# A change to a kernel

A Trainium2 kernel in raw Bass. Each change is traced through the code before it is run; then its result is given, and at the end why.

## The inputs

From the reference program:

~~~python
kernel_name = 'mk_audio_tower_d2_tok_audfeat768_r4_dc8526'
~~~

The reference program's inputs, by name, type and shape:

~~~text
x: float32 [16, 750, 192]
L0_tok_gamma: float32 [192]
L0_tok_beta: float32 [192]
L0_tok_w: float32 [192]
L0_tok_b: float32 [1]
L0_attn_log_lambda: float32 [192, 16]
L0_attn_Wd: float32 [192, 192]
L0_attn_bd: float32 [192]
L0_attn_WB: float32 [16, 192]
L0_attn_WC: float32 [16, 192]
L0_attn_Wout: float32 [192, 3072]
L0_attn_bout: float32 [192]
L0_ffn_gate_w: float32 [192, 16]
L0_ffn_gate_b: float32 [16]
L0_ffn_bias: float32 [16]
L0_ffn_Wu: float32 [16, 192, 128]
L0_ffn_bu: float32 [16, 128]
L0_ffn_Wg: float32 [16, 192, 128]
L0_ffn_bg: float32 [16, 128]
L0_ffn_Wd: float32 [16, 128, 192]
L0_ffn_bd: float32 [16, 192]
L0_ffn_sWu: float32 [192, 128]
L0_ffn_sbu: float32 [128]
L0_ffn_sWg: float32 [192, 128]
L0_ffn_sbg: float32 [128]
L0_ffn_sWd: float32 [128, 192]
L0_ffn_sbd: float32 [192]
L1_attn_w_qkv: float32 [576, 192]
L1_attn_b_qkv: float32 [576]
L1_attn_w_proj: float32 [192, 192]
L1_attn_b_proj: float32 [192]
L1_ffn_ln_w: float32 [192]
L1_ffn_w_router: float32 [192, 16]
L1_ffn_wi: float32 [16, 192, 768]
L1_ffn_wo: float32 [16, 768, 192]
~~~

## The kernel

This version passes the check below. Parts that the changes do not touch are left out, as marked.

~~~python
from contextlib import ExitStack
import concourse.bass as bass
from concourse import mybir
F32 = mybir.dt.float32
BF16 = mybir.dt.bfloat16
F32R = mybir.dt.float32r
I32 = mybir.dt.int32
U32 = mybir.dt.uint32
ALU = mybir.AluOpType
ACT = mybir.ActivationFunctionType
AX = mybir.AxisListType.X
NB, N_IN, D = 16, 750, 192
# ... lines 13 to 18 stand in the diff
def semaphores(nc, ctx, prefix):
    mine = []
    def sem(name):
        mine.append(nc.alloc_semaphore(prefix + name))
        return mine[-1]
# ... lines 24 to 28 left out
class Steps:
    def __init__(self, eng, sem, per=0, turn=0):
        self.eng, self.sem, self.base, self.n, self.per = eng, sem, turn * per, 0, per
    def after(self, ins):
        ins.then_inc(self.sem, 1)
        self.n += 1
        self.eng.wait_ge(self.sem, self.base + self.n)
# ... lines 36 to 38 left out
    def wait(self, back=0):
        if self.n > back:
            self.eng.wait_ge(self.sem, self.base + (self.n - back))
    def end(self):
        assert self.n == self.per, (self.n, self.per)
RSQRT_STEPS = 11
def rsqrt(nc, st, y, v, h):
    st.after(nc.vector.tensor_scalar(h.bitcast(I32), v.bitcast(I32), 1, None, ALU.logical_shift_right))
    st.after(nc.vector.tensor_scalar(y.bitcast(I32), h.bitcast(I32), -1.0, float(0x5F3759DF), ALU.mult, ALU.add))
    for _ in range(3):
        st.after(nc.vector.tensor_tensor(h, y, y, ALU.mult))
        st.after(nc.vector.scalar_tensor_tensor(h, h, -0.5, v, ALU.mult, ALU.mult))
        st.after(nc.vector.scalar_tensor_tensor(y, h, 1.5, y, ALU.add, ALU.mult))
def token_selection(nc, x, gamma, beta, w, b0, score_d, h0):
    P, G = 125, N_IN // 125
    R = 4
    PER_S, PER_R = 3 + RSQRT_STEPS + 3, (2 * G - 1) + 3
# ... lines 56 to 62 stand in the diff
        stats, mv = sb("stats", [P, G, 6]), sb("mv", [P, G, 2])
        dot, ve, rs, hh = (sb(n, [P, G]) for n in ("dot", "ve", "rs", "hh"))
        sc = sb("sc", [P, 2, G])
        srow = sb("srow", [P, 2, N_IN])
        earlier = sb("earlier", [P, G, N_IN], BF16)
# ... lines 68 to 73 left out
        s_x = [sem(f"s_x{k}") for k in range(R)]
# ... lines 75 to 80 left out
        s_go = sem("s_go")
# ... lines 82 to 84 left out
        def _(sp):
            for dst, src in ((gam, gamma), (bet, beta), (wr, w)):
                sp.dma_start(dst[:, :], src.rearrange("(a d) -> a d", a=1).broadcast_to([P, D])).then_inc(s_const, 16)
# ... lines 88 to 94 stand in the diff
            def body(b, i, k, left):
                act.wait_ge(s_score, b + 1)
                act.dma_start(score_d[b].rearrange("(p g) -> p g", p=P), sc[:, k % 2, :]).then_inc(s_scored, 16)
                act.wait_ge(s_scored, b * 16 + 16)
                act.wait_ge(s_ranked, at(b, 1, -1))
                act.dma_start(srow[:, k % 2, :], score_d[b].rearrange("(a n) -> a n", a=1).broadcast_to([P, N_IN]))\
                    .then_inc(s_row[k % 2], 16)
            turns(act, NB, R, body)
        @block.gpsimd
        def _(pool):
            pool.memset(earlier[:, :, :], 1.0).then_inc(s_mask0, 1)
            pool.wait_ge(s_mask0, 1)
            pool.affine_select(out=earlier[:, :, :], in_=earlier[:, :, :], compare_op=ALU.is_gt, fill=0.0,
                               base=0, pattern=[[1, G], [-1, N_IN]], channel_multiplier=G).then_inc(s_mask, 1)
            last_row = pool.to_reg(T - 1)
            def body(b, i, k, left):
                pool.wait_ge(s_dest, b + 1)
# ... lines 112 to 118 stand in the diff
                pool.wait_ge(s_kept[k], 16 * G * (NB // R))
        @block.vector
        def _(dve):
# ... lines 122 to 130 left out
            pre.after(v.memset(base[:, :], 0.0))
            dve.sem_inc(s_ranked, CREDIT)
# ... lines 133 to 139 stand in the diff
                    ins = v.bn_stats(stats[:, g, :], x3[:, g, :])
                st.after(ins)
                v.tensor_reduce(dot[:, :], prod[:, :].rearrange("p (g d) -> p g d", g=G), AX, ALU.add)
                for g in range(G):
                    ins = v.bn_aggr(mv[:, g, :], stats[:, g, :])
# ... lines 145 to 150 stand in the diff
                dve.wait_ge(s_scored, b * 16)
                v.tensor_scalar(sc[:, k % 2, :], hh[:, :], cst[:, 0:1], None, ALU.add).then_inc(s_score, 1)
                st.end()
# ... lines 154 to 182 left out
def at(turn, per, n):
    return turn * per + (CREDIT + n)
# ... lines 185 to 197 left out
def ssm(nc, h0, loglam, wd, bd, wb, wc, wout, bout, ct_d, h1):
    NS, NU, NA = 16, 24, 128
    NH = D - NA
# ... lines 201 to 211 stand in the diff
        sem = semaphores(nc, ctx, "b_")
# ... lines 213 to 217 left out
        wbcT = sb("wbcT", [KC, KT, 128])
        woutT = sb("woutT", [128, NU, D])
        ll, la, nlam = sb("ll", [128, NU]), sb("la", [128, NU]), sb("nlam", [128, NU])
# ... lines 221 to 232 stand in the diff
        bs = sb("bs", [96, 2, S], BF16)
        br, b2 = sb("br", [96, H0W]), sb("b2", [96, H0W], BF16)
        cs = sb("cs", [128, 2, S])
        cb = sb("cb", [128, 3, GU, S])
        ae, hs, ys = (sb(n, [128, RING, S]) for n in ("ae", "hs", "ys"))
        pB = ps("pB", [128, 2, 1024])
        pF = ps("pF", [128, 512])
        pA = ps("pA", [TP, 3, 512])
        s_w, s_id0, s_id, s_wT, s_wTc, s_lam, s_pre = (sem(n) for n in (
            "s_w", "s_id0", "s_id", "s_wT", "s_wTc", "s_lam", "s_pre"))
        s_h = [sem(f"s_h{k}") for k in range(2)]
# ... lines 244 to 253 stand in the diff
            for k in range(2):
                body(k, 0, k, k == 0, False)
            with eng.Fori(1, NB // 2 - 1) as i:
                for k in range(2):
                    body(i * 2 + k, i, k, False, False)
            for k in range(2):
                body(NB - 2 + k, NB // 2 - 1, k, False, k == 1)
        @block.sync
        def _(sp):
# ... lines 263 to 270 left out
                sp.dma_start(bdc[64 * t:64 * t + 64, 1:2], bd[NA:D].rearrange("(e a) -> e a", a=1)).then_inc(s_w, 16)
# ... lines 272 to 283 stand in the diff
                    sp.wait_ge(s["ys"], at(b, NU, (g - 2) * GU))
                    if g * GU < NS:
                        src = ct_d[b, g * GU:(g + 1) * GU, :].rearrange("(a n) l -> a (n l)", a=1)
                        sp.dma_start(cb[:, g % 3, :, :].rearrange("p n l -> p (n l)"),
                                     src.broadcast_to([128, GU * S])).then_inc(s_cb[g % 3], 16)
                    else:
                        j = g * GU - NS
                        for t in range(2):
                            src = ct_d[b, 2 * j:2 * j + 2 * GU, :].rearrange("(n t) l -> t n l", t=2)
                            sp.dma_start(cb[64 * t:64 * t + 64, g % 3, :, :],
# ... lines 294 to 303 stand in the diff
        def cb_count(g):
# ... lines 305 to 307 left out
        def _(pool):
# ... lines 309 to 316 left out
            for g in range(3):
# ... lines 318 to 321 left out
                pool.wait_ge(s_id, 2 + 2 * g)
# ... lines 323 to 334 stand in the diff
                        pool.wait_ge(s_cb[g % 3], b * CB_ALL[g % 3] + cb_count(g))
                    pool.wait_ge(s["hs"], at(b, NU, u + 1))
# ... lines 337 to 347 stand in the diff
            a_eng = nc.scalar
            a_eng.wait_ge(s["front"], at(b, FS, step + 1))
# ... lines 350 to 380 left out
        def front_act_late(b, i, k, step):
            if step >= 7:
# ... lines 383 to 385 left out
                a_eng.wait_ge(s["bR"], at(b, 2, half + 1))
                a_eng.activation(bs[32:64, k, lo:hi], br[32:64, 0:hi - lo], ACT.Copy)
                a_eng.activation(b2[64:96, 0:hi - lo], br[64:96, 0:hi - lo], ACT.Copy).then_inc(s["b2"], 1)
# ... lines 389 to 399 stand in the diff
            for n in ("faR", "b1", "b2", "ln", "ae", "xn"):
# ... lines 401 to 413 left out
            def body(b, i, k, first, last):
                for u in range(NU):
                    q = 0 if u < NS else 1
                    if u == 0:
                        act.wait_ge(s["delta"], at(b, 4, 4))
                    act.wait_ge(s["hs"], at(b, NU, u + 1 - RING))
                    act.activation(ae[:, u % RING, :], delta[:, k, q, :], ACT.Exp, scale=nlam[:, u:u + 1])\
# ... lines 421 to 432 stand in the diff
            if step == 0:
                pe.wait_ge(s["xn"], at(b, 1, 1))
            pe.wait_ge(s["faR"], at(b, FS, step))
# ... lines 436 to 452 left out
        def _(pe):
# ... lines 454 to 482 left out
            def spread(b, k, u):
                if u == 0:
                    pe.wait_ge(s["bs"], at(b, 2, 2))
                pe.wait_ge(s["hs"], at(b, NU, u + 1 - 2))
                for lo, hi in CUT:
                    ins = pe.matmul(pB[:, u % 2, OFF + lo:OFF + hi], sel[:, u, :], bs[:, k, lo:hi], start=True, stop=True)
# ... lines 489 to 497 stand in the diff
                ins.then_inc(s["wo"], 1)
            for u in range(2):
                spread(0, 0, u)
            def body(b, i, k, first, last):
                for u in range(NU):
# ... lines 503 to 506 left out
                    if u >= LAG or not first:
                        project(b, u - LAG)
                    if u in FRONT_AT and not last:
                        front_pe(b + 1, i + k, 1 - k, FRONT_AT[u])
# ... lines 511 to 532 stand in the diff
                q, half = (step - 3) // 2, (step - 3) % 2
                lo, hi = HALF[half]
                dve.wait_ge(s["ln"], at(b, 4, step - 2))
# ... lines 536 to 543 left out
        def front_dve_late(b, i, k, step):
            dve = nc.vector
            if step >= 7:
                half = step - 7
                lo, hi = HALF[half]
                dve.wait_ge(s["b2"], at(b, 2, half + 1))
                v.tensor_tensor(bs[64:96, k, lo:hi], br[64:96, 0:hi - lo], b2[64:96, 0:hi - lo],
                                ALU.subtract)\
                    .then_inc(s["bs"], 1)
# ... lines 553 to 561 stand in the diff
            for c in range(KT):
                ins = v.tensor_copy(wdT[:, c, D:256], pF[0:KC, 2 * c * KC + NA:(2 * c + 2) * KC])
# ... lines 564 to 585 left out
            def finish(b, i, k):
                dve.wait_ge(s["wo"], at(b, NU, NU))
                dve.wait_ge(s["hb"], at(b, 1, 1))
                dve.wait_ge(s_out[k], i * 16)
                for c in range(3):
                    n = 2 if c < 2 else 1
# ... lines 592 to 598 stand in the diff
                    dve.wait_ge(s["ae"], at(b, NU, u + 1))
                    dve.wait_ge(s["bm"], at(b, NU, u + 1))
                    dve.wait_ge(s["ys"], at(b, NU, u + 1 - RING))
                    v.tensor_tensor_scan(hs[:, u % RING, :], ae[:, u % RING, :], pB[:, u % 2, OFF:OFF + S], 0.0,
                                         ALU.mult, ALU.add).then_inc(s["hs"], 1)
# ... lines 604 to 617 stand in the diff
    E, HID, G = 16, 128, 8
    EA = E + 1
    CT, NC = 4, T // (4 * TP)
    N = CT * TP
    STAT_AT, LN_AT = {12: 0, 13: 1, 14: 2}, 15
    FRONT_AT = {0: 0, 1: 1, 2: 2, 11: 3}
    ROUTE_AT = {3: (0,), 4: (1,), 5: (2,), 6: (3,), 7: (4,), 8: (5,), 9: (6,), 10: (7, 8)}
    GROUPS = ((0, 5), (5, 9), (9, 13), (13, 17))
    FS = 5
    VP = 1 + 1 + RSQRT_STEPS + 1
    RP = 20
    HI, LO = 0, 1
    PARTS = ((HI, HI), (HI, LO), (LO, HI))
    KA, KB = 128, D - 128
# ... lines 632 to 636 left out
    with ExitStack() as ctx:
        sem = semaphores(nc, ctx, "cw_")
        shapes = [[128, EA, HID]] * 4 + [[HID, EA, D]]
        raw = [ctx.enter_context(nc.sbuf_tensor(f"cw_raw{n}", sh, F32)) for n, sh in enumerate(shapes)]
# ... lines 641 to 645 left out
        def _(sp):
# ... lines 647 to 649 left out
            for n, (we, ws) in enumerate(((wu, swu), (wg, swg))):
                for r in range(2):
                    into = raw[2 + n][r * KB:(r + 1) * KB, :, :]
# ... lines 653 to 668 left out
    with keep, ExitStack() as ctx:
        sb = lambda name, shape, dt=F32: ctx.enter_context(nc.sbuf_tensor("c_" + name, shape, dt))
        ps = lambda name, shape: ctx.enter_context(nc.psum_tensor("c_" + name, shape, F32))
        sem = semaphores(nc, ctx, "c_")
# ... lines 673 to 676 left out
        gw_s = sb("gw_s", [128, KT, E])
# ... lines 678 to 680 left out
        xn = sb("xn", [TP, CT, 2 * KA])
        stats, mv = sb("stats", [TP, CT, 6]), sb("mv", [TP, CT, 2])
        ve, rs, hh, nb_ = (sb(n, [TP, CT]) for n in ("ve", "rs", "hh", "nb"))
        xT = sb("xT", [128, 2, KT, N])
        xp = [sb(f"xp{p}", [128, 2, KT, N], F32R) for p in range(2)]
# ... lines 686 to 696 left out
        pD, pF = ps("pD", [TP, 2, 512]), ps("pF", [128, 512])
        s_w, s_id0, s_id, s_bn, s_bc, s_va, s_ro, s_go = (sem(n) for n in (
            "s_w", "s_id0", "s_id", "s_bn", "s_bc", "s_va", "s_ro", "s_go"))
        s_h = [sem(f"s_h{k}") for k in range(2)]
# ... lines 701 to 737 left out
            def body(c, i, k, last):
                if not last:
                    sp.wait_ge(s["xn1"], at(c, 1, 1))
                    sp.dma_start(h[:, k, :, :], tiles(h1, c + 2)).then_inc(s_h[k], 16)
                sp.wait_ge(s_out[k], i * 16)
                sp.dma_start(y[:, k, :, :], tiles(h1, c)).then_inc(s_y[k], 16)
                if last < 2:
                    weights(c + 1, range(len(GROUPS)))
                store(c, k)
# ... lines 747 to 751 left out
        def _(pool):
            pool.memset(ident[:, :], 0.0).then_inc(s_id0, 1)
# ... lines 754 to 759 stand in the diff
            pool.affine_select(out=tri[:, :, :], in_=tri[:, :, :], compare_op=ALU.is_ge, fill=1.0, base=0,
                               pattern=[[-1, E], [1, E]], channel_multiplier=0).then_inc(s_id, 1)
            for n in ("lo", "xl"):
# ... lines 763 to 772 stand in the diff
                    r = (e + k) % 2
                    pool.wait_ge(s["hi"], at(c, EA, e + 1))
                    pool.wait_ge(s["dn"], at(c, EA, e - 1))
                    nc.gpsimd.tensor_tensor(ap[LO][:, r, :], ac[:, r, :], ap[HI][:, r, :].bitcast(F32), ALU.subtract)\
                        .then_inc(s["lo"], 1)
                    if e == 8 and last < 2:
                        x_low(c + 1, 1 - k)
            two_a_turn(pool, NC, body)
        def front_pe(c, i, k, step):
            pe = nc.tensor
            if step < 2:
# ... lines 784 to 786 left out
                else:
                    pe.wait_ge(s["xT"], at(c, 2, 1))
                for t in range(CT):
                    ins = pe.transpose(pF[:, t * TP:(t + 1) * TP], xn[:, t, step * KA:(step + 1) * KA],
                                       ident[0:TP, 0:TP])
# ... lines 792 to 800 stand in the diff
                    ins = pe.transpose(pF[0:EA, t * TP:(t + 1) * TP], w[:, k, t, :], ident[0:TP, 0:TP])
            else:
                pe.wait_ge(s["wT"], at(c, 1, 1))
                pe.wait_ge(s["fin"], at(c, 1, 0))
# ... lines 805 to 809 left out
        def _(pe):
# ... lines 811 to 820 left out
            def up_gate(c, k, e):
                if e == 0:
                    pe.wait_ge(s["xl"], at(c, 1, 1))
                pe.wait_ge(s["ac"], at(c, EA, e - 1))
                for p, ws, wt in ((pU, wu_s, wu_t), (pG, wg_s, wg_t)):
                    into = p[:, (e + k) % 2, 0:N]
# ... lines 827 to 833 stand in the diff
                for t in range(CT):
                    for n, (a, b) in enumerate(PARTS):
# ... lines 836 to 854 left out
        def front_act(c, i, k, step):
# ... lines 856 to 866 left out
        def normalise(c, i, k):
# ... lines 868 to 870 left out
            for t in range(CT):
                ins = act.activation(xn[:, t, 0:D], h[:, k, t, :], ACT.Identity, bias=nb_[:, t:t + 1],
                                     scale=rs[:, t:t + 1])
# ... lines 874 to 933 left out
                v.scalar_tensor_tensor(nb_[:, :], mv[:, :, 0], -1.0, rs[:, :], ALU.mult, ALU.mult).then_inc(s["stat"], 1)
# ... lines 935 to 938 left out
        def ranks(st, x, n, steps=range(5)):
# ... lines 940 to 1042 left out
        ins = v.bn_stats(stats[:, t, :], rows[:, t, :])
# ... lines 1044 to 1046 left out
        ins = v.bn_aggr(mv[:, t, :], stats[:, t, :])
# ... lines 1048 to 1057 left out
def attention_inputs(nc, ctx0, h2, w_qkv, b_qkv, w_proj, xn_d, xt_d, v_d, qk_d, vq_d, K):
    v, a = nc.vector, nc.scalar
    with ExitStack() as ctx:
        sb = lambda name, shape, dt=F32: ctx.enter_context(nc.sbuf_tensor("d_" + name, shape, dt))
        sem = semaphores(nc, ctx, "d_")
        ps = lambda name, shape, dt=F32: ctx.enter_context(nc.psum_tensor("d_" + name, shape, dt))
        h, xn = sb("h", [TP, 2, TT, D]), sb("xn", [TP, 2, TT, D])
        stats, mv = sb("stats", [TP, TT, 6]), sb("mv", [TP, TT, 2])
        ve, hh = sb("ve", [TP, TT]), sb("hh", [TP, TT])
        rs, nb_ = sb("rs", [TP, 2, TT]), sb("nb", [TP, 2, TT])
# ... lines 1068 to 1073 left out
        s_w, s_v, s_v2, s_go, s_id0, s_id, s_all, s_t, s_tc, s_m0, s_gs = (sem(n) for n in (
            "s_w", "s_v", "s_v2", "s_go", "s_id0", "s_id", "s_all", "s_t", "s_tc", "s_m0", "s_gs"))
        s_h = [sem(f"s_h{k}") for k in range(2)]
# ... lines 1077 to 1079 left out
        rows = lambda x, b: x[bass.ds(b * S, S), :].rearrange("(t p) d -> p t d", p=TP)
# ... lines 1081 to 1123 left out
            act.sem_inc(s["xn"], CREDIT)
            def body(b, i, k, last):
                act.wait_ge(s["stat"], at(b, 1, 1))
                act.wait_ge(s["max"], at(b, 1, -1))
                act.wait_ge(s_out[k], i * 16)
                act.sem_inc(s_go, 1)
                for t in range(TT):
                    ins = act.activation(xn[:, k, t, :], h[:, k, t, :], ACT.Identity, bias=nb_[:, k, t:t + 1],
                                         scale=rs[:, k, t:t + 1])
                ins.then_inc(s["xn"], 1)
# ... lines 1134 to 1136 left out
            dve.sem_inc(s["stat"], CREDIT)
# ... lines 1138 to 1201 left out
    for again in range(2):
        with ExitStack() as ctx:
# ... lines 1204 to 1206 left out
            ps = lambda name, shape, dt=F32: ctx.enter_context(nc.psum_tensor(pre + name, shape, dt))
# ... lines 1208 to 1210 left out
            xT = sb("xT", [KC, 2, KT, S], BF16)
# ... lines 1212 to 1229 left out
                    def body(b, i, k, last):
                        sp.wait_ge(s["xr"], at(b, 1, -1))
                        sp.sem_inc(s_gs, 1)
                        sp.dma_start(x[:, k, :], xn_d[b]).then_inc(s_x[k], 16)
# ... lines 1234 to 1414 left out
                    def body(b, i, k, last):
                        act.wait_ge(s["max"], at(b, 1, -1))
                        for r in range(6):
                            act.wait_ge(s["qk"], at(b, 6, r + 1))
                            act.activation(y[:, k, r, :], pQ[:, r % 3, OFF:OFF + S], ACT.Identity,
                                           bias=K["bqi"][:, r:r + 1], scale=K["cqi"][:, r // 3:r // 3 + 1])\
                                .then_inc(s["y"], 1)
# ... lines 1422 to 1445 left out
def attention(nc, h2, w_qkv, b_qkv, w_proj, b_proj, scratch, h3, until=9):
    with ExitStack() as ctx0:
        sb = lambda name, shape, dt=F32: ctx0.enter_context(nc.sbuf_tensor("k_" + name, shape, dt))
# ... lines 1449 to 1461 left out
def attention_heads(nc, scratch, K, b_proj, h2, h3):
    v = nc.vector
    NQ = NHD * TT
    MAXR = bass.bass_isa.ReduceOp.max
    with ExitStack() as ctx:
        sb = lambda name, shape, dt=F32: ctx.enter_context(nc.sbuf_tensor("g_" + name, shape, dt))
        sem = semaphores(nc, ctx, "g_")
        RING = 4
# ... lines 1470 to 1474 left out
        pS = ctx.enter_context(nc.psum_tensor("g_pS", [TP, RING, 1024], F32))
        s_m0, s_all, s_v, s_go, s_i, s_c = (sem(n) for n in ("s_m0", "s_all", "s_v", "s_go", "s_i", "s_c"))
# ... lines 1477 to 1505 left out
            pe.sem_inc(s["S"], CREDIT)
# ... lines 1507 to 1521 left out
            def body(b, i, k, last):
                act.wait_ge(s_o[k], i * 16)
                act.wait_ge(s["min"], at(b, 1, 0))
                for q in range(NQ):
                    act.wait_ge(s["mn"], at(b, NQ, q + 1))
                    x = pS[:, q % RING, OFF:OFF + S]
                    nc.scalar.activation(x, x, ACT.Exp, bias=stt[:, k, 0, q:q + 1], scale=K["cs"][0:TP, 0:1],
                                         accum_out=stt[:, k, 1, q:q + 1]).then_inc(s["exp"], 1)
# ... lines 1530 to 1543 left out
            def body(b, i, k, last):
                dve.wait_ge(s_o[k], i * 16)
                for q in range(NQ):
                    dve.wait_ge(s["S"], at(b, NQ, q + 1))
                    dve.wait_ge(s["mn"], at(b, NQ, q - 1))
                    v.tensor_scalar(junk[:, q % 2, :], pS[:, q % RING, OFF:OFF + S], csn[:, 0:1], 3.0e38, ALU.mult, ALU.min,
                                    accum_out=stt[:, k, 0, q:q + 1]).then_inc(s["mn"], 1)
                    if q == 6:
                        lowest(b - 1, 1 - k)
# ... lines 1553 to 1560 left out
        sb = lambda name, shape, dt=F32: ctx.enter_context(nc.sbuf_tensor("h_" + name, shape, dt))
        sem = semaphores(nc, ctx, "h_")
# ... lines 1563 to 1566 left out
        ln, r1 = sb("ln", [TP, NB, NQ]), sb("r1", [TP, NQ])
# ... lines 1568 to 1574 left out
        s_m0, s_all, s_v, s_go, s_i, s_om, s_st, s_ln, s_a = (sem(n) for n in (
            "s_m0", "s_all", "s_v", "s_go", "s_i", "s_om", "s_st", "s_ln", "s_a"))
# ... lines 1577 to 1680 left out
            act.sem_inc(s["E"], CREDIT)
            act.wait_ge(s_st, 16)
            nc.scalar.activation(ln[:, :, :], stt[:, :, 1, :], ACT.Ln, scale=K["sc"][0:TP, 6:7]).then_inc(s_ln, 1)
            def body(b, i, k, last):
                for u in range(NQ):
                    act.wait_ge(s["S"], at(b, NQ, u + 1))
                    act.wait_ge(s["P"], at(b, NQ, u + 1 - RING))
                    slot = SEQ.index(("tile", u)) % 3
                    nc.scalar.activation(ex[:, u % RING, :], pS[0:TP, slot, OFF:OFF + S], ACT.Exp,
                                         scale=K["cs"][0:TP, 0:1]).then_inc(s["E"], 1)
# ... lines 1691 to 1761 left out
        sb = lambda name, shape, dt=F32: ctx.enter_context(nc.sbuf_tensor("i_" + name, shape, dt))
        sem = semaphores(nc, ctx, "i_")
        o, orr = sb("o", [128, 2, HG * S]), sb("orr", [128, 2, HG * S])
        oq = sb("oq", [128, 2, HG, S], BF16)
        h, hb, y = sb("h", [TP, 2, TT, D]), sb("hb", [TP, 2, TT, D]), sb("y", [TP, 2, TT, D])
        bp, mg = sb("bp", [TP, D]), sb("mg", [128, 1])
        pY = ctx.enter_context(nc.psum_tensor("i_pY", [TP, 2, 4, 512], F32))
        s_w, s_go, s_m = sem("s_w"), sem("s_go"), sem("s_m")
        s_in = [sem(f"s_in{k}") for k in range(2)]
        s_h = [sem(f"s_h{k}") for k in range(2)]
# ... lines 1772 to 1774 left out
        rows = lambda x, b: x[bass.ds(b * S, S), :].rearrange("(t p) d -> p t d", p=TP)
# ... lines 1776 to 1797 left out
            pool.sem_inc(s["hb"], CREDIT)
            pool.memset(mg[:, :], MAGIC).then_inc(s_m, 1)
            pool.wait_ge(s_w, 16)
            def body(b, i, k, last):
                pool.wait_ge(s_h[k], i * 16 + 16)
                pool.wait_ge(s["y"], at(b, 1, -1))
                pool.tensor_tensor(hb[:, k, :, :], h[:, k, :, :],
                                   bp[:, :].rearrange("p (a d) -> p a d", a=1).broadcast_to([TP, TT, D]),
                                   ALU.add).then_inc(s["hb"], 1)
# ... lines 1807 to 1811 left out
            def body(b, i, k, last):
                act.wait_ge(s_in[k], i * 16 + 16)
                act.wait_ge(s["oq"], at(b, 1, -1))
                nc.scalar.activation(orr[:, k, :], o[:, k, :], ACT.Identity, bias=mg[:, 0:1],
                                     scale=K["co"][:, 1:2]).then_inc(s["rr"], 1)
# ... lines 1817 to 1820 left out
            def body(b, i, k, last):
                pe.wait_ge(s["oq"], at(b, 1, 1))
                pe.wait_ge(s["y"], at(b, 1, -1))
                for t in range(TT):
                    for g in range(HG):
                        ins = pe.matmul(pY[:, k, t // 2, t % 2 * D:(t % 2 + 1) * D], oq[:, k, g, t * TP:(t + 1) * TP],
                                        K["wpT"][:, g, :], start=(g == 0), stop=(g == HG - 1))
                ins.then_inc(s["Y"], 1)
# ... lines 1829 to 1852 left out
def switch_experts(nc, h3, ln_w, w_router, wi, wo, slot_x, slot_y, nrm_d, out):
    E, F, CAP = 16, 768, 64
# ... lines 1855 to 1859 left out
    with ExitStack() as keep:
# ... lines 1861 to 1865 left out
        with ExitStack() as ctx:
            sb = lambda name, shape, dt=F32: ctx.enter_context(nc.sbuf_tensor("n_" + name, shape, dt))
            ps = lambda name, shape: ctx.enter_context(nc.psum_tensor("n_" + name, shape, F32))
            sem = semaphores(nc, ctx, "n_")
            ZW = 3072
# ... lines 1871 to 1874 left out
            stats, mv = sb("stats", [TP, TT, 6]), sb("mv", [TP, TT, 2])
            R = 4
            ve, rs, nb_ = (sb(n, [TP, 2, 2, TT]) for n in ("ve", "rs", "nb"))
            hh = sb("hh", [TP, 2, TT])
            xs = sb("xs", [TP, TT, D])
            nx = sb("nx", [TP, R, TT, D])
            xT = sb("xT", [KC, 2 * TT, TP])
# ... lines 1882 to 1939 left out
                def body(c, i, k, left):
                    pool.wait_ge(s["dest"], at(c, 1, 1))
                    pool.sem_inc(s_go, 1)
                    for t in range(TT):
                        pool.indirect_dma_start(slot_x, bass.IndirectOffsetOnAxis(ap=to[:, k, t:t + 1], axis=0),
                                                nx[:, k, t, :], None,
                                                bounds_check=last_slot, oob_is_err=False).then_inc(s_sc[k], 16)
# ... lines 1947 to 2017 left out
                def body(c, i, k, left):
                    if left:
                        copies_act(act, c + 1)
                    act.wait_ge(s["lg"], at(c, 1, 1))
                    nc.scalar.activation(ex[:, :, :], lg[:, :, :], ACT.Exp).then_inc(s["ex"], 1)
                    if left > 1:
                        rows_act(act, c + 2, k % 2)
                        base_act(act, c + 2, k % 2)
# ... lines 2026 to 2045 left out
                v.tensor_scalar(vr[:, 0, :], rr[:, 0, :], 1.0, None, ALU.add).then_inc(s["stat"], 1)
# ... lines 2047 to 2102 left out
        with ExitStack() as ctx:
            sb = lambda name, shape, dt=F32: ctx.enter_context(nc.sbuf_tensor("o_" + name, shape, dt))
            ps = lambda name, shape: ctx.enter_context(nc.psum_tensor("o_" + name, shape, F32))
            sem = semaphores(nc, ctx, "o_")
            CT, CE = 2, 4
            CS = CT * 128
            CB, NTURN = 2 * CE, E // 2
            XR = 4
            assert CE * CS == NB * CAP
            HI, LO = 0, 1
# ... lines 2113 to 2117 left out
            xT = [sb(f"xT{p}", [KC, 2, KT, CS], F32R) for p in range(2)]
# ... lines 2119 to 2122 left out
            s_x = [sem(f"s_x{k}") for k in range(XR)]
            s_y = [sem(f"s_y{k}") for k in range(2)]
            s_go = sem("s_go")
# ... lines 2126 to 2134 left out
            def _(sp):
# ... lines 2136 to 2140 left out
                def rows(c, r):
                    sp.dma_start(xr[:, r, :, :], slot_x[bass.ds(c * CS, CS), :].rearrange("(p t) d -> p t d", p=128))\
                        .then_inc(s_x[r], 16)
# ... lines 2144 to 2198 left out
                def body(c, i, j, last):
                    if not last or j + 2 < CB:
                        transposes(c + 2, i + (j + 2) // CB, (j + 2) % CB)
                    if not last or j + 1 < CB:
                        hidden(c + 1, i + (j + 1) // CB, (j + 1) % CB)
                    result(c, i, j)
# ... lines 2205 to 2208 left out
                act.sem_inc(s["hh"], CREDIT)
# ... lines 2210 to 2228 left out
                def body(c, i, j, last):
                    if not last or j + 2 < CB:
                        columns(c + 2, i + (j + 2) // CB, (j + 2) % CB)
                    if not last or j + 1 < CB:
                        relu(c + 1, i + (j + 1) // CB, (j + 1) % CB)
                    if j % CE == 1 and not (last and j > CE):
                        act.wait_ge(s["Y"], at(c, 1, -1))
                        split_weights(i * 2 + (j // CE + 1), 1 - j // CE)
# ... lines 2237 to 2267 left out
                def body(c, i, j, last):
                    if not last or j + 2 < CB:
                        columns(c + 2, i + (j + 2) // CB, (j + 2) % CB)
                    if not last or j + 1 < CB:
                        relu(c + 1, i + (j + 1) // CB, (j + 1) % CB)
                    dve.wait_ge(s["Y"], at(c, 1, 1))
                    dve.wait_ge(s_y[j % 2], i * (16 * CE) + 16 * (j // 2))
                    v.tensor_copy(yr[:, j % 2, :, :], pY[:, j % 2, 0:CT * D].rearrange("p (t d) -> p t d", t=CT))\
                        .then_inc(s["y"], 1)
# ... lines 2277 to 2289 left out
                def body(c, i, k, left):
                    act.wait_ge(s_sum, at(c, 1, 1 - GR))
                    act.sem_inc(s_go, 1)
                    act.dma_start(got[:, k, :, :].rearrange("p t d -> p (t d)"), nrm_d[c]).then_inc(s_n[k], 16)
# ... lines 2294 to 2298 left out
                def body(c, i, k, left):
                    pool.wait_ge(s_n[k], i * 16 + 16)
                    pool.wait_ge(s_at, at(c, 1, 1))
                    pool.sem_inc(s_go, 1)
                    for t in range(TT):
                        pool.indirect_dma_start(got[:, k, t, :], None, slot_y,
                                                bass.IndirectOffsetOnAxis(ap=at_[:, k, t:t + 1], axis=0),
                                                bounds_check=last_slot, oob_is_err=False).then_inc(s_g[k], 16)
# ... lines 2307 to 2331 left out
                def body(c, i, k, left):
                    sp.wait_ge(s_sum, at(c, 1, 1))
                    sp.sem_inc(s_go, 1)
                    sp.dma_start(out[c].rearrange("(t p) d -> p t d", p=TP), base[:, bass.ds(c * TT, TT), :])\
                        .then_inc(s_out, 16)
                turns(sp, NB, GR, body)
                sp.wait_ge(s_out, 16 * NB)
def trunk(nc, x, tok_gamma, tok_beta, tok_w, tok_b, ssm_lam, ssm_wd, ssm_bd, ssm_wb, ssm_wc, ssm_wout, ssm_bout,
# ... lines 2340 to 2346 stand in the diff
                  dram("wt", (T // (4 * TP), 17, 4 * TP)), h2)
    scratch = {
        "xn": dram("xn", (NB, TP, TT * D)), "xt": dram("xt", (NB, KC, KT * S), BF16),
# ... lines 2350 to 2381 left out
~~~

## The check

Each version is built for the chip and then run in the instruction-level simulator with its race detector on. The run must end, and the outputs must be finite and agree with the reference within bounds. A version can fail by a data race, a semaphore race, a deadlock, NaN or inf, wrong values, a read of memory that it has not written, or a refusal by the build. The simulator fills memory that was never written with NaN and refuses most reads of bytes that still belong to an earlier tile. The race detector takes semaphore waits and drains, with what follows from them, as order. Queue order serves between TensorE's matmuls and transposes, except in the row-tile case below; on another engine it does not order a compute instruction's write after an earlier compute instruction's read, whatever the distance. It also counts as data races, when nothing orders them, two engines on one PSUM bank and 32-partition quadrant, reads included; two matmuls from different row tiles of one tiling mode into one bank and quadrant; and two Pool instructions in which different Q7 cores both read or both write the same 16 partitions, the cores being counted from each operand's start partition. A wait on an engine's compute instruction covers its earlier compute instructions. Most reads of SBUF or PSUM bytes last written under another tensor's name are refused, padding included.

## Change 1, to the kernel above

~~~diff
--- before.py
+++ after.py
@@ -13,6 +13,7 @@
 S = 525
 T = NB * S
 TP, TT = 105, 5
+DS = D + 2
 OFF = 512 - (S + 1) // 2
 CUT = ((0, 512 - OFF), (512 - OFF, S))
 KC, KT = 96, 2
@@ -56,7 +57,7 @@
     with ExitStack() as ctx:
         sb = lambda name, shape, dt=F32: ctx.enter_context(nc.sbuf_tensor("a_" + name, shape, dt))
         sem = semaphores(nc, ctx, "a_")
-        xt = sb("xt", [P, R, G * D])
+        xt = sb("xt", [P, R, G, DS])
         prod = sb("prod", [P, G * D])
         gam, bet, wr, bb = sb("gam", [P, D]), sb("bet", [P, D]), sb("wr", [P, D]), sb("bb", [P, 1])
         gw, bw, sgw, cst = sb("gw", [P, D]), sb("bw", [P, D]), sb("sgw", [P, 1]), sb("cst", [P, 1])
@@ -88,7 +89,7 @@
             sp.dma_start(bb[:, :], b0.rearrange("(a d) -> a d", a=1).broadcast_to([P, 1])).then_inc(s_const, 16)
             def body(b, i, k, left):
                 sp.wait_ge(s_kept[k], i * (16 * G))
-                sp.dma_start(xt[:, k, :], x[b].rearrange("(p g) d -> p (g d)", p=P)).then_inc(s_x[k], 16)
+                sp.dma_start(xt[:, k, :, 0:D], x[b].rearrange("(p g) d -> p g d", p=P)).then_inc(s_x[k], 16)
             turns(sp, NB, R, body)
         @block.scalar
         def _(act):
@@ -112,7 +113,7 @@
                 pool.sem_inc(s_go, 1)
                 for g in range(G):
                     pool.indirect_dma_start(h0, bass.IndirectOffsetOnAxis(ap=dest[:, k, g:g + 1], axis=0),
-                                            xt[:, k, g * D:(g + 1) * D], None,
+                                            xt[:, k, g, :], None,
                                             bounds_check=last_row, oob_is_err=False).then_inc(s_kept[k], 16)
             turns(pool, NB, R, body)
             for k in range(R):
@@ -133,7 +134,7 @@
             def scores(b, i, k):
                 st = Steps(dve, s_v, PER_S, b)
                 dve.wait_ge(s_x[k], i * 16 + 16)
-                x3 = xt[:, k, :].rearrange("p (g d) -> p g d", g=G)
+                x3 = xt[:, k, :, 0:D]
                 v.tensor_tensor(prod[:, :].rearrange("p (g d) -> p g d", g=G), x3,
                                 gw[:, :].rearrange("p (a d) -> p a d", a=1).broadcast_to([P, G, D]), ALU.mult)
                 for g in range(G):
@@ -145,6 +146,8 @@
                 st.after(ins)
                 st.after(v.tensor_scalar(ve[:, :], mv[:, :, 1], 1e-5, None, ALU.add))
                 rsqrt(nc, st, rs[:, :], ve[:, :], hh[:, :])
+                v.tensor_copy(xt[:, k, :, D], rs[:, :])
+                v.scalar_tensor_tensor(xt[:, k, :, D + 1], mv[:, :, 0], -1.0, rs[:, :], ALU.mult, ALU.mult)
                 st.after(v.tensor_scalar(hh[:, :], mv[:, :, 0], sgw[:, 0:1], None, ALU.mult))
                 st.after(v.tensor_tensor(hh[:, :], dot[:, :], hh[:, :], ALU.subtract))
                 st.after(v.tensor_tensor(hh[:, :], hh[:, :], rs[:, :], ALU.mult))
@@ -201,11 +204,12 @@
     H0W, H1W = 263, S - 263
     HALF = [(0, H0W), (H0W, S)]
     RING = 4
-    LAG = 3
+    LAG = 2
     FS = 9
     GU, NG = 4, NU // 4
-    FRONT_AT = {2 * s + 3: s for s in range(FS)}
-    VP = 1 + 1 + RSQRT_STEPS + 1
+    FRONT_AT = {2 * s + 1: s for s in range(FS)}
+    ACT_LAG, DVE_LAG = 4, 3
+    HB_AT = {5: 0, 8: 1, 11: 2}
     with ExitStack() as ctx:
         sb = lambda name, shape, dt=F32: ctx.enter_context(nc.sbuf_tensor("b_" + name, shape, dt))
         ps = lambda name, shape: ctx.enter_context(nc.psum_tensor("b_" + name, shape, F32))
@@ -221,12 +225,10 @@
         bdc = sb("bdc", [128, 2])
         bo = sb("bo", [TP, D])
         sel = sb("sel", [96, NU, 128], BF16)
-        h = sb("h", [TP, 2, TT, D])
+        h = sb("h", [TP, 2, TT, DS])
         hb = sb("hb", [TP, 2, TT, D])
         ho = sb("ho", [TP, 2, TT, D])
         xn = sb("xn", [TP, TT, D])
-        stats, mv = sb("stats", [TP, TT, 6]), sb("mv", [TP, TT, 2])
-        ve, rs, hh, nb_ = (sb(n, [TP, TT]) for n in ("ve", "rs", "hh", "nb"))
         xT = sb("xT", [KC, KT, S])
         za, zr, zl = sb("za", [128, 2, H0W]), sb("zr", [128, 2, H0W]), sb("zl", [128, 2, H0W])
         delta = sb("delta", [128, 2, 2, S])
@@ -244,10 +246,10 @@
         s_cb = [sem(f"s_cb{k}") for k in range(3)]
         s_ct = [sem(f"s_ct{k}") for k in range(2)]
         s_out = [sem(f"s_out{k}") for k in range(2)]
-        names = ("stat", "xn", "front", "faR", "b1", "bR", "b2", "bs", "ln", "delta", "B", "bm", "ae", "hs", "ys",
+        names = ("xn", "front", "faR", "b1", "bR", "b2", "bs", "ln", "delta", "B", "bm", "ae", "hs", "ys",
                  "wo", "fin", "hb")
         s = {n: sem("q_" + n) for n in names}
-        s_va, s_aa, s_go = sem("s_va"), sem("s_aa"), sem("s_go")
+        s_aa = sem("s_aa")
         block = ctx.enter_context(nc.Block())
         v, a = nc.vector, nc.scalar
         def batches(eng, body):
@@ -272,12 +274,9 @@
             sp.dma_start(bdc[:, 0:1], bd[0:NA].rearrange("(e a) -> e a", a=1)).then_inc(s_w, 16)
             sp.dma_start(bo[:, :], bout.rearrange("(a d) -> a d", a=1).broadcast_to([TP, D])).then_inc(s_w, 16)
             rows = lambda x, b: x[bass.ds(b * S, S), :].rearrange("(t p) d -> p t d", p=TP)
-            sp.dma_start(h[:, 0, :, :], rows(h0, 0)).then_inc(s_h[0], 16)
-            def body(b, i, k, first, last):
-                if not last:
-                    sp.wait_ge(s["xn"], at(b, 1, 0))
-                    sp.wait_ge(s["hb"], at(b, 1, 0))
-                    sp.dma_start(h[:, 1 - k, :, :], rows(h0, b + 1)).then_inc(s_h[1 - k], 16)
+            for k in range(2):
+                sp.dma_start(h[:, k, :, :], rows(h0, k)).then_inc(s_h[k], 16)
+            def body(b, i, k, first, last, load):
                 sp.wait_ge(s_ct[k], i * 32 + 32)
                 for g in range(NG):
                     n_dma = 16 if g * GU < NS else 32
@@ -294,10 +293,20 @@
                                          src[t:t + 1].broadcast_to([64, GU, S])).then_inc(s_cb[g % 3], 16)
                     if g == 3 and not first:
                         store(b - 1, 1 - k)
+                    if g == NG - 1 and load:
+                        sp.wait_ge(s["xn"], at(b, 1, 1))
+                        sp.wait_ge(s["hb"], at(b, 1, 1))
+                        sp.dma_start(h[:, k, :, :], rows(h0, b + 2)).then_inc(s_h[k], 16)
             def store(b, k):
-                sp.wait_ge(s["fin"], at(b, 1, 1))
+                sp.wait_ge(s["fin"], at(b, 3, 3))
                 sp.dma_start(rows(h1, b), ho[:, k, :, :]).then_inc(s_out[k], 16)
-            batches(sp, body)
+            for k in range(2):
+                body(k, 0, k, k == 0, False, True)
+            with sp.Fori(1, NB // 2 - 1) as i:
+                for k in range(2):
+                    body(i * 2 + k, i, k, False, False, True)
+            for k in range(2):
+                body(NB - 2 + k, NB // 2 - 1, k, False, k == 1, False)
             store(NB - 1, 1)
             for k in range(2):
                 sp.wait_ge(s_out[k], 16 * (NB // 2))
@@ -323,12 +332,16 @@
                 m = sel[32 * g:32 * g + 32, NS:NU, :].rearrange("p j (t e) -> p j t e", t=2)
                 pool.affine_select(out=m, in_=m, compare_op=ALU.not_equal, fill=1.0, base=0,
                                    pattern=[[-2, NS // 2], [-1, 2], [0, NH]], channel_multiplier=1).then_inc(s_id, 1)
+            def biased(b, i, k, c):
+                if c == 0:
+                    pool.wait_ge(s_h[k], i * 16 + 16)
+                    pool.wait_ge(s["fin"], at(b, 3, -3))
+                n = 2 if c < 2 else 1
+                ins = pool.tensor_tensor(hb[:, k, 2 * c:2 * c + n, :], h[:, k, 2 * c:2 * c + n, 0:D],
+                                         bo[:, :].rearrange("p (a d) -> p a d", a=1).broadcast_to([TP, n, D]), ALU.add)
+                if c == 2:
+                    ins.then_inc(s["hb"], 1)
             def body(b, i, k, first, last):
-                pool.wait_ge(s_h[k], i * 16 + 16)
-                pool.wait_ge(s["fin"], at(b, 1, -1))
-                pool.tensor_tensor(hb[:, k, :, :], h[:, k, :, :],
-                                   bo[:, :].rearrange("p (a d) -> p a d", a=1).broadcast_to([TP, TT, D]),
-                                   ALU.add).then_inc(s["hb"], 1)
                 for u in range(NU):
                     g = u // GU
                     if u % GU == 0:
@@ -337,11 +350,15 @@
                     pool.wait_ge(s["wo"], at(b, NU, u + 1 - RING))
                     pool.tensor_tensor(ys[:, u % RING, :], hs[:, u % RING, :], cb[:, g % 3, u % GU, :],
                                        ALU.mult).then_inc(s["ys"], 1)
+                    if u in HB_AT and not last:
+                        biased(b + 1, i + k, 1 - k, HB_AT[u])
             pool.wait_ge(s_w, 16 * 11)
             for r in range(2):
                 pool.wait_ge(s_id, 7 + r)
                 pool.tensor_copy(w_hi[:, r, :, :].rearrange("p j (t e) -> p (j t) e", t=2),
                                  wout_n[:, r, :].rearrange("p (d n) -> p n d", n=NS)[:, :, NA:D]).then_inc(s_id, 1)
+            for c in range(3):
+                biased(0, 0, 0, c)
             batches(pool, body)
         def front_act(b, i, k, step, ln_ready=None):
             n = b * 1
@@ -389,11 +406,11 @@
                 a_eng.wait_ge(s["faR"], at(b, FS, step + 1))
                 a_eng.dma_start(ct_d[b, :, lo:hi], cs[96:96 + NS, k, lo:hi]).then_inc(s_ct[k], 16)
         def front_ln_act(b, i, k):
-            nc.scalar.wait_ge(s["stat"], at(b, 1, 1))
+            nc.scalar.wait_ge(s_h[k], i * 16 + 16)
             nc.scalar.wait_ge(s["front"], at(b, FS, 0))
             for t in range(TT):
-                ins = nc.scalar.activation(xn[:, t, :], h[:, k, t, :], ACT.Identity, bias=nb_[:, t:t + 1],
-                                           scale=rs[:, t:t + 1])
+                ins = nc.scalar.activation(xn[:, t, :], h[:, k, t, 0:D], ACT.Identity, bias=h[:, k, t, D + 1:D + 2],
+                                           scale=h[:, k, t, D:D + 1])
             ins.then_inc(s["xn"], 1)
         @block.scalar
         def _(act):
@@ -421,12 +438,12 @@
                         .then_inc(s["ae"], 1)
                     if not last:
                         ii = i + k
-                        if u == 2:
+                        if u == 1:
                             front_ln_act(b + 1, ii, 1 - k)
-                        if u - 1 in FRONT_AT:
-                            front_act(b + 1, ii, 1 - k, FRONT_AT[u - 1])
-                        if u - 2 in FRONT_AT:
-                            front_act_late(b + 1, ii, 1 - k, FRONT_AT[u - 2])
+                        if u - ACT_LAG in FRONT_AT:
+                            front_act(b + 1, ii, 1 - k, FRONT_AT[u - ACT_LAG])
+                        if u - ACT_LAG - 1 in FRONT_AT:
+                            front_act_late(b + 1, ii, 1 - k, FRONT_AT[u - ACT_LAG - 1])
             batches(act, body)
         def front_pe(b, i, k, step):
             pe = nc.tensor
@@ -489,9 +506,9 @@
                 ins.then_inc(s["B"], 1)
             def project(b, u):
                 pe.wait_ge(s["ys"], at(b, NU, u + 1))
-                if u == 0:
-                    pe.wait_ge(s["fin"], at(b, 1, 0))
                 for t in range(TT):
+                    if u == 0 and t % 2 == 0:
+                        pe.wait_ge(s["fin"], at(b, 3, t // 2 - 2))
                     into = pA[:, t // 2, (t % 2) * D:(t % 2 + 1) * D]
                     ins = pe.matmul(into, ys[:, u % RING, t * TP:(t + 1) * TP], woutT[:, u % NU, :],
                                     start=(u == 0 and t % 2 == 0), stop=(u % NU == NU - 1), skip_group_check=True)
@@ -511,22 +528,6 @@
             batches(pe, body)
             for u in range(NU - LAG, NU):
                 project(NB - 1, u)
-        def front_stat(b, i, k):
-            dve = nc.vector
-            st = Steps(dve, s_va, VP, b)
-            dve.wait_ge(s_h[k], i * 16 + 16)
-            dve.wait_ge(s["xn"], at(b, 1, 0))
-            for t in range(TT):
-                ins = v.bn_stats(stats[:, t, :], h[:, k, t, :])
-            st.after(ins)
-            dve.sem_inc(s_go, 1)
-            for t in range(TT):
-                ins = v.bn_aggr(mv[:, t, :], stats[:, t, :])
-            st.after(ins)
-            st.after(v.tensor_scalar(ve[:, :], mv[:, :, 1], 1e-5, None, ALU.add))
-            rsqrt(nc, st, rs[:, :], ve[:, :], hh[:, :])
-            st.end()
-            v.scalar_tensor_tensor(nb_[:, :], mv[:, :, 0], -1.0, rs[:, :], ALU.mult, ALU.mult).then_inc(s["stat"], 1)
         def front_dve(b, i, k, step):
             dve = nc.vector
             if 3 <= step < 7:
@@ -553,9 +554,8 @@
                 dve.wait_ge(s["bs"], at(b, 2, half + 1))
         @block.vector
         def _(dve):
-            for n in ("stat", "bR", "bs", "delta", "bm", "hs", "fin"):
+            for n in ("bR", "bs", "delta", "bm", "hs", "fin"):
                 dve.sem_inc(s[n], CREDIT)
-            front_stat(0, 0, 0)
             dve.wait_ge(s_wT, 1)
             for c in range(KT):
                 ins = v.tensor_copy(wdT[:, c, 0:D], pF[0:KC, 2 * c * KC:(2 * c + 2) * KC])
@@ -592,7 +592,7 @@
                     ins = v.tensor_tensor(ho[:, k, 2 * c:2 * c + n, :],
                                           pA[:, c, 0:n * D].rearrange("p (t d) -> p t d", t=n),
                                           hb[:, k, 2 * c:2 * c + n, :], ALU.add)
-                ins.then_inc(s["fin"], 1)
+                    ins.then_inc(s["fin"], 1)
             def body(b, i, k, first, last):
                 for u in range(NU):
                     weigh(b, k, u)
@@ -604,14 +604,12 @@
                     if u == LAG and not first:
                         finish(b - 1, i - 1 + k, 1 - k)
                     if not last:
-                        if u == 0:
-                            front_stat(b + 1, i + k, 1 - k)
-                        if u - 3 in FRONT_AT:
-                            front_dve_late(b + 1, i + k, 1 - k, FRONT_AT[u - 3])
-                        if FRONT_AT.get(u - 3, FS) < 7:
-                            front_dve(b + 1, i + k, 1 - k, FRONT_AT[u - 3])
-                        if FRONT_AT.get(u - 1, 0) >= 7:
-                            front_dve(b + 1, i + k, 1 - k, FRONT_AT[u - 1])
+                        if u - DVE_LAG - 1 in FRONT_AT:
+                            front_dve_late(b + 1, i + k, 1 - k, FRONT_AT[u - DVE_LAG - 1])
+                        if FRONT_AT.get(u - DVE_LAG, FS) < 7:
+                            front_dve(b + 1, i + k, 1 - k, FRONT_AT[u - DVE_LAG])
+                        if FRONT_AT.get(u - 2, 0) >= 7:
+                            front_dve(b + 1, i + k, 1 - k, FRONT_AT[u - 2])
             batches(dve, body)
             finish(NB - 1, NB // 2 - 1, 1)
 def dense_experts(nc, h1, gate_w, gate_b, bias, wu, bu, wg, bg, wd, bd, swu, sbu, swg, sbg, swd, sbd, wt_d, h2):
@@ -754,6 +752,8 @@
             pool.memset(tri[:, :, :], 0.0).then_inc(s_id0, 1)
             pool.memset(w[:, :, :, :], 1.0).then_inc(s_id0, 1)
             pool.wait_ge(s_id0, 3)
+            pool.memset(gw_s[KB:2 * KB, 1, :], 0.0).then_inc(s_id0, 1)
+            pool.wait_ge(s_id0, 4)
             pool.affine_select(out=ident[:, :], in_=ident[:, :], compare_op=ALU.not_equal, fill=1.0, base=0,
                                pattern=[[-1, 128]], channel_multiplier=1).then_inc(s_id, 1)
             pool.wait_ge(s_id, 1)
@@ -763,10 +763,8 @@
                 pool.sem_inc(s[n], CREDIT)
             def x_low(c, k):
                 pool.wait_ge(s["xh"], at(c, 1, 1))
-                for cc, rows in enumerate((KA, KB)):
-                    ins = nc.gpsimd.tensor_tensor(xp[LO][0:rows, k, cc, :], xT[0:rows, k, cc, :],
-                                                  xp[HI][0:rows, k, cc, :].bitcast(F32), ALU.subtract)
-                ins.then_inc(s["xl"], 1)
+                nc.gpsimd.tensor_tensor(xp[LO][:, k, :, :], xT[:, k, :, :], xp[HI][:, k, :, :].bitcast(F32), ALU.subtract)\
+                    .then_inc(s["xl"], 1)
             x_low(0, 0)
             def body(c, i, k, last):
                 for e in range(EA):
@@ -792,9 +790,9 @@
             elif step == 2:
                 pe.wait_ge(s["xT"], at(c, 2, 2))
                 for t in range(CT):
-                    for cc, rows in enumerate((KA, KB)):
-                        ins = pe.matmul(pF[0:TP, t * E:(t + 1) * E], xT[0:rows, k, cc, t * TP:(t + 1) * TP],
-                                        gw_s[0:rows, cc, :], start=(cc == 0), stop=(cc == KT - 1))
+                    for cc in range(KT):
+                        ins = pe.matmul(pF[0:TP, t * E:(t + 1) * E], xT[:, k, cc, t * TP:(t + 1) * TP],
+                                        gw_s[:, cc, :], start=(cc == 0), stop=(cc == KT - 1))
             elif step == 3:
                 pe.wait_ge(s["w"], at(c, 1, 1))
                 for t in range(CT):
@@ -827,7 +825,7 @@
                     for n, (a, b) in enumerate(PARTS):
                         pe.matmul(into, ws[b][:, e, :], xp[a][:, k, 0, :], start=(n == 0), stop=False)
                     pe.matmul(into, wt[:, e, :], xp[HI][:, k, 1, :], start=False, stop=False)
-                    ins = pe.matmul(into, wt[0:KB, e, :], xp[LO][0:KB, k, 1, :], start=False, stop=True)
+                    ins = pe.matmul(into, wt[:, e, :], xp[LO][:, k, 1, :], start=False, stop=True)
                 ins.then_inc(s["ug"], 1)
             def down(c, k, e):
                 pe.wait_ge(s["lo"], at(c, EA, e + 1))
@@ -2340,7 +2338,8 @@
           gate_w, gate_b, gate_bias, wu, bu, wg, bg, wd, bd, swu, sbu, swg, sbg, swd, sbd,
           w_qkv, b_qkv, w_proj, b_proj, ln_w, w_router, wi, wo, out):
     dram = lambda name, shape, dt=F32: nc.dram_tensor("dram_" + name, shape, dt, kind="Internal").ap()
-    h0, h1, h2, h3 = (dram(f"h{n}", (T, D)) for n in range(4))
+    h0 = dram("h0", (T, DS))
+    h1, h2, h3 = (dram(f"h{n}", (T, D)) for n in range(1, 4))
     token_selection(nc, x, tok_gamma, tok_beta, tok_w, tok_b, dram("score", (NB, N_IN)), h0)
     ssm(nc, h0, ssm_lam, ssm_wd, ssm_bd, ssm_wb, ssm_wc, ssm_wout, ssm_bout, dram("ct", (NB, 16, S)), h1)
     dense_experts(nc, h1, gate_w, gate_b, gate_bias, wu, bu, wg, bg, wd, bd, swu, sbu, swg, sbg, swd, sbd,
~~~

### Trace

1. Hunks in order.
- `DS = D + 2` = 194.
- `xt` becomes `[P, R, G, DS]`; its load fills columns `0:D`; the scatter sends `xt[:, k, g, :]` to `h0`; `x3` is the `0:D` view.
- Two new VectorE writes to `xt[:, k, :, D]` and `D + 1`.
- ssm: `LAG` 2, `FRONT_AT` keys 1..17, `ACT_LAG` 4, `DVE_LAG` 3, `HB_AT`; `h` widened; statistics tiles, `stat`, `s_va`, `s_go` removed.
- SP: both `h` slots loaded first, reload at `g == NG - 1`; `fin` counts 3 per batch.
- Pool: `biased` in three pieces.
- ScalarE: scale and bias from `h`; front steps moved.
- PE: `fin` wait per `pA` bank. VectorE: `front_stat` removed, front steps moved.
- dense_experts: memset of `gw_s[64:128, 1, :]`; `x_low`, gate matmul and last up/gate matmul use 128 rows.
- `h0` is `(T, 194)`.

2. New VectorE writes, read-after-write. `rsqrt` ends in `st.after`, so `rs` is complete before both read it; `mv` was waited on earlier. No `st.after` is added, so `PER_S` holds. The following `st.after` covers both writes, since a wait on an instruction covers earlier ones, and that also orders the next batch's rewrites of `rs` and `mv`.

3. Is the write to columns 192 and 193 of slot k ordered after the scatter of batch b-4, which now reads them? SP waits `s_kept[k] >= i*96` before the load, and VectorE waits `s_x[k]`. The chain closes it. The scatter waits `s_dest`, raised by VectorE in omitted lines after the scores. The load writes 192 columns and VectorE the other two, so all 194 are written before the scatter. `xt` grows by 192 bytes a partition.

4. `fin` counts, relative to CREDIT. After finish(b) the value is 3b+3.
- `store`: `at(b,3,3)` = 3b+3, all three banks.
- `biased(b)`: 3b-3 means finish(b-2), the last reader of `hb[:, k]`.
- `project`, u == 0: 3b-2, 3b-1, 3b for t = 0, 2, 4, which are banks 0, 1, 2 of finish(b-1).
For b = 0, `biased` waits CREDIT-3; existing waits such as `u + 1 - RING` = -3 and `(g - 2) * GU` = -8 go as low. PE writing bank 0 while VectorE reads bank 1 touches different banks.

5. `h` reload. SP in batch b loads `h[:, k]` with batch b+2 after `xn >= b+1` and `hb >= b+1`, the two readers of batch b. With `front_stat` gone there is no third reader printed. Loads run for b = 0..13, filling 2..15. Consumers wait `i*16+16` with `i + k`: b=0 asks `s_h[1] >= 16`; b=1 asks `s_h[0] >= 32`, the load issued in batch 0; b=14 asks `s_h[1] >= 128`, the eighth load. Could load b+2 overtake a wait for load b? Both waiters pass before raising `xn` and `hb`, which SP waits on.

6. Cycle through that load? SP reaches g=5 of batch b after `ys >= 24b+12`, needing nothing of batch b+1. ScalarE waits for the load issued in batch b-1 at u=1 of batch b; Pool at u=5. Neither blocks that earlier load. Pool at u=5 of batch b waits `fin >= 3b`, finish(b-1), issued at VectorE u=2. `hb` for b+1 completes at Pool u=11, long before finish(b+1).

7. `LAG = 2`. finish(b-1) at VectorE u=2 waits `wo >= 24b`, project(b-1, 23), issued at PE u=1, needing ys(b-1, 23). PE u=2 issues project(b,0), waiting on finish(b-1). Finish follows scan(b,2), which needs spread(b,2); the prologue spreads 0 and 1, so PE runs spreads ahead, though the body's spread lines are left out. That ordering leaves no cycle.

8. Front schedule. PE issues step s at u=2s+1; ScalarE handles it at 2s+5, late part at 2s+6. PE step s waits `faR >= s`, the release of step s-1 at ScalarE u=2s+3, after ae(2s+3). That exp waits `hs >= 2s`, scan 2s-1. That scan needs spread(2s-1), project(2s-5) through `ys` and `wo`, all issued before PE u=2s+1. No cycle here, but PE stalls: blocked at end of u=2s+1, it has spread about 2s+3 and projected 2s-1.
Step 0 at PE u=1 waits `xn`, ScalarE u=1. Satisfied.

9. VectorE steps 3..6 run at u=2s+4 (10, 12, 14, 16) and wait `ln >= step-2`. If `ln` comes from `front_act` at ScalarE u=2s+5, that needs ae(2s+5), waiting scan(2s+1), done; PE step s needs ScalarE u=2s+3. If it comes from the late part at 2s+6, ae(2s+6) waits scan(2s+2), also done by VectorE u=2s+4. ScalarE issued ae(2s+4) earlier. Either placement is met.

10. Steps 7 and 8: `front_dve` at VectorE u=17, 19; late part at `u-4`, so 19, 21, late first at 19. `front_dve(7)` presumably awaits PE step 7 (u=15), which needs `faR >= 7`, ScalarE u=17, ae(17) waiting scan 13. Fine. If it also awaits ScalarE u=19, ae(19) waits scan 15. Fine. Late 7 at VectorE 19 waits `b2` from ScalarE u=20: ae(20) waits scan 16, and `bR` came at 17. Step 8 at VectorE 19: PE u=17 needs `faR >= 8`; if ScalarE releases at u=19 or 20 it is met; VectorE late 7 precedes step 8, so `br` is read before rewriting, guarded by the `bs` wait. Late 8 at 21 waits ScalarE u=22, ae(22) waiting scan 18. The last ScalarE key is 17+5=22 < 24, so every step is issued. The bodies of `front_act` and `front_dve` are left out.

11. `xn` rewrite waits `front >= 9b`, all PE steps of the previous front. The removed `stat` wait is replaced by `s_h`, which now carries the statistics.

12. dense_experts, `xT` and `xp` rows 64..127 of chunk 1. The transposes read `xn[:, t, step*128:(step+1)*128]` of a 256-wide tile, and the unchanged line `pe.matmul(into, wt[:, e, :], xp[HI][:, k, 1, :]` already reads all 128 rows. `raw[2+n]` is loaded twice over `r*KB`, so both halves carry meaning. If `wt` holds the high weights above and low below, with x duplicated, the extended matmul adds x_lo·w_lo, a tiny correct term. If `xp[HI]` is copied from `xT` on 128 rows, `xT` is written there; those copies are left out. Gate rows 64..127 meet zeros.

13. `gw_s` memset ordering. Pool waits `s_id0 >= 4` before the select that raises `s_id`; a PE wait on `s_id` for `ident` covers it. The load of `gw_s` is left out; previous reads used rows `0:64` of chunk 1, disjoint from the memset. Pool-to-Pool core rule: the memset starts at partition 64 with output-relative cores, but it is issued after the wait for 3 and followed by the wait for 4. `x_low` becomes one instruction with all operands at partition 0.

14. Weighing. No printed line shows a missing order, count error or cycle. The riskiest accesses are the 128-row read of `xT[:, k, 1, :]`, supported by the 256-column transpose and the existing full-row `xp[HI]` matmul, and the reload of `h`, closed by `sp.wait_ge(s["hb"], at(b, 1, 1))` with the `xn` wait. The forecast is a pass, with deadlock in omitted front code and an unwritten read as residual risks.

Verdict before the run: it passes the check (chance of passing: 66 in 100).

### Result

The version passed the check. It also gave the right result on a Trainium2 chip.

## Why change 1 passed

A near version failed with a data race:

~~~text
RaceCondition: Serialization hazard (Pool instruction with Q7 core 4 writing SBUF partitions 64-79 then Pool instruction with Q7 core 0 writing SBUF partitions 64-79): the earlier instruction is Pool instruction #551 and engine Pool is only synchronized with Pool instructions through #548 when the current instruction issues; two Q7 cores both reading, or both writing, the same 16 SBUF partitions at the same time can corrupt data and hang the Pool engine (seen on trn2 hardware). Make the Pool engine wait for the earlier instruction's completion before it issues the current one.
Earlier instruction:
[cut]
~~~

From that version to this one:

~~~diff
--- before.py
+++ after.py
@@ -752,6 +752,7 @@
             pool.memset(tri[:, :, :], 0.0).then_inc(s_id0, 1)
             pool.memset(w[:, :, :, :], 1.0).then_inc(s_id0, 1)
-            pool.memset(gw_s[KB:2 * KB, 1, :], 0.0)
             pool.wait_ge(s_id0, 3)
+            pool.memset(gw_s[KB:2 * KB, 1, :], 0.0).then_inc(s_id0, 1)
+            pool.wait_ge(s_id0, 4)
             pool.affine_select(out=ident[:, :], in_=ident[:, :], compare_op=ALU.not_equal, fill=1.0, base=0,
                                pattern=[[-1, 128]], channel_multiplier=1).then_inc(s_id, 1)
~~~

The place most likely to break was the new Pool memset of `gw_s[KB:2 * KB, 1, :]`. With `KB = D - 128` = 64 it starts at partition 64. Q7 cores are counted from the operand's start partition, so core 0 writes partitions 64-79. The memsets of `ident`, `tri` and `w` are sliced from partition 0, so core 4 writes partitions 64-79 in each one that reaches that far. `ident` and `w` do, being used over `TP` = 105 partitions; the shape of `tri` is left out.

The deciding rule comes from the message: two Q7 cores must not write the same 16 partitions at once, even in different tensors. The Trainium skill's "GPSIMD Engine Reference" adds that consecutive Pool instructions are no barrier between cores.

In the near version the memset came before `pool.wait_ge(s_id0, 3)`. The message reports core 4 in #551, then core 0, with Pool synchronized only through #548. The message is cut before it names the two. The core 0 instruction is the `gw_s` memset: it starts at partition 64 and is the only compute instruction that the diff moves. #551 is likely the `w` memset, the last of the three before it.

This version issues it after `pool.wait_ge(s_id0, 3)`, which covers the three earlier memsets. Its own `.then_inc(s_id0, 1)` and `pool.wait_ge(s_id0, 4)` keep it apart from the `affine_select` on `ident`, where core 4 writes partitions 64-79 again. Without that second wait a like race would likely follow (not run). The passing kernel's three memsets need no wait between them because they write different tensors and, sharing one start partition, each 16 partitions keep one core.

The trace in hindsight. Step 13 decided it, naming both `s_id0` waits; step 14 did not rank that memset as the risk.

Step 6, "needing nothing of batch b+1", is false: Pool reaches `ys` count 12 only after `biased(b + 1, ...)` at u=5, which waits on `s_h` for batch b+1. That load was issued in batch b-1, so no cycle forms.

Step 8, "project(2s-5) through `ys` and `wo`", is false: scan 2s-1 waits for `ys` of unit 2s-5, which waits for `wo` count 2s-8, project(2s-9).

Steps 3, 7, 9, 10, 12 and 13 rested partly on left-out lines or guesses. The result settles those doubts: no deadlock, no unwritten read of `xT` rows 64..127, and values within bounds.

To carry over. When a Pool compute instruction is added whose operand starts at a partition other than 0, count the Q7 cores from that start and compare with the Pool instructions before and after it. Where different cores write the same 16 partitions, check for a completion wait on each side.
